# A change to a kernel

A Trainium2 kernel in raw Bass. Each change is traced through the code before it is run; then its result is given, and at the end why.

## The inputs

The reference program's inputs, by name, type and shape:

~~~text
x: float32 [2, 1024, 256]
ctx_1024: float32 [2, 154, 256]
mask_BxS2_bf1: bool [2, 154]
mask_Bx1xSxS2_if1: int32 [2, 1, 1024, 154]
L0_attn_W_DKV: float32 [256, 64]
L0_attn_W_UK: float32 [64, 256]
L0_attn_W_UV: float32 [64, 256]
L0_attn_W_UQ: float32 [256, 256]
L0_attn_W_O: float32 [256, 256]
L0_xattn_gm: float32 [256]
L0_xattn_bm: float32 [256]
L0_xattn_gl: float32 [256]
L0_xattn_bl: float32 [256]
L0_xattn_Wq: float32 [256, 1024]
L0_xattn_Wk: float32 [256, 1024]
L0_xattn_Wv: float32 [256, 1024]
L0_xattn_Wo: float32 [1024, 256]
L0_ffn_router_w: float32 [256, 8]
L0_ffn_router_b: float32 [8]
L0_ffn_expert_w: float32 [8, 256, 256]
L0_ffn_expert_b: float32 [8, 256]
L1_attn_Wqkv: float32 [768, 256]
L1_attn_bqkv: float32 [768]
L1_attn_Wproj: float32 [256, 256]
L1_attn_bproj: float32 [256]
L1_xattn_Wq: float32 [256, 256]
L1_xattn_bq: float32 [256]
L1_xattn_Wk: float32 [256, 256]
L1_xattn_bk: float32 [256]
L1_xattn_Wv: float32 [256, 256]
L1_xattn_bv: float32 [256]
L1_xattn_Wo: float32 [256, 256]
L1_xattn_bo: float32 [256]
L1_ffn_w_gate: int32 [768, 256]
L1_ffn_w_up: int32 [768, 256]
L1_ffn_w_down: int32 [256, 768]
L2_attn_in_proj_w: float32 [256, 1024]
L2_attn_conv_w: float32 [512, 4]
L2_attn_conv_b: float32 [512]
L2_attn_x_proj_w: float32 [512, 48]
L2_attn_dt_proj_w: float32 [16, 512]
L2_attn_dt_proj_b: float32 [512]
L2_attn_A_log: float32 [512, 16]
L2_attn_D: float32 [512]
L2_attn_out_proj_w: float32 [512, 256]
L2_attn_ln_g: float32 [256]
L2_attn_ln_b: float32 [256]
L2_attn_ff_w1: float32 [256, 1024]
L2_attn_ff_b1: float32 [1024]
L2_attn_ff_w2: float32 [1024, 256]
L2_attn_ff_b2: float32 [256]
L2_xattn_w_sim: float32 [768]
L2_xattn_b_sim: float32 [1]
L2_xattn_W_qv: float32 [1024, 256]
L2_xattn_b_qv: float32 [256]
L2_ffn_ln1_w: float32 [256]
L2_ffn_ln2_w: float32 [256]
L2_ffn_wq: float32 [256, 256]
L2_ffn_wk: float32 [256, 256]
L2_ffn_wv: float32 [256, 256]
L2_ffn_wo: float32 [256, 256]
L2_ffn_gate_w: float32 [8, 256]
L2_ffn_w1: float32 [8, 512, 256]
L2_ffn_w2: float32 [8, 256, 512]
L2_ffn_w3: float32 [8, 512, 256]
L3_attn_W_DQ: float32 [128, 16]
L3_attn_W_UQ: float32 [16, 128]
L3_attn_W_DKV: float32 [256, 16]
L3_attn_W_UKV: float32 [32, 256]
L3_attn_W_QR: float32 [64, 16]
L3_attn_W_KR: float32 [64, 16]
L3_attn_W_O: float32 [16, 16]
L3_attn_q_norm_w: float32 [16]
L3_attn_k_norm_w: float32 [16]
L3_xattn_Wq: float32 [256, 256]
L3_xattn_Wk: float32 [256, 256]
L3_xattn_Wv: float32 [256, 256]
L3_xattn_Wo: float32 [256, 256]
L3_xattn_bo: float32 [256]
L3_ffn_wq: float32 [256, 256]
L3_ffn_bq: float32 [256]
L3_ffn_wk: float32 [256, 256]
L3_ffn_bk: float32 [256]
L3_ffn_wv: float32 [256, 256]
L3_ffn_bv: float32 [256]
L3_ffn_wo: float32 [256, 256]
L3_ffn_bo: float32 [256]
L3_ffn_ln1_g: float32 [256]
L3_ffn_ln1_b: float32 [256]
L3_ffn_ln2_g: float32 [256]
L3_ffn_ln2_b: float32 [256]
L3_ffn_wr: float32 [256, 8]
L3_ffn_w1: float32 [8, 256, 1024]
L3_ffn_b1: float32 [8, 1024]
L3_ffn_w2: float32 [8, 1024, 256]
L3_ffn_b2: float32 [8, 256]
~~~

## The kernel

This version passes the check below. Parts that the changes do not touch are left out, as marked.

~~~python
from contextlib import ExitStack
import numpy as np
import concourse.bass as bass
from concourse import mybir
F32 = mybir.dt.float32
BF16 = mybir.dt.bfloat16
I32 = mybir.dt.int32
U8 = mybir.dt.uint8
F32R = mybir.dt.float32r
ALU = mybir.AluOpType
ACT = mybir.ActivationFunctionType
AX = mybir.AxisListType
NEG = -1e30
S = 1024
NT = 16
KC = 154
D = 256
QH = 96
QM = 98
# ... lines 20 to 25 stand in the diff
        self.sem, self.unit, self.n, self.at = sem, unit, 0, {}
class Step:
    def __init__(self, inst):
        self.inst = inst
    def then_inc(self, mark, key):
        if self.inst is None:
            assert key not in mark.at, key
            mark.n += mark.unit
            mark.at[key] = mark.n
        else:
            self.inst.then_inc(mark.sem, mark.unit)
class Engine:
    def __init__(self, real, own):
        self.real, self.own, self.past = real, own, {}
    def wait_ge(self, mark, key):
        if self.real is not None and self.past.get(id(mark), 0) < mark.at[key]:
            self.past[id(mark)] = mark.at[key]
            self.real.wait_ge(mark.sem, mark.at[key])
# ... lines 44 to 51 left out
    def matmul(self, *a, **k):
        return Step(self.real and self.real.matmul(*a, **k))
    def transpose(self, *a, **k):
        return Step(self.real and self.real.transpose(*a, **k))
    def activation(self, *a, **k):
        return Step(self.real and self.real.activation(*a, **k))
    def tensor_tensor(self, *a, **k):
        return Step(self.real and self.real.tensor_tensor(*a, **k))
    def tensor_scalar(self, *a, **k):
        return Step(self.real and self.real.tensor_scalar(*a, **k))
    def scalar_tensor_tensor(self, *a, **k):
        return Step(self.real and self.real.scalar_tensor_tensor(*a, **k))
# ... lines 64 to 67 left out
    def tensor_copy(self, *a, **k):
        return Step(self.real and self.real.tensor_copy(*a, **k))
# ... lines 70 to 82 left out
        return Step(self.real and self.real.indirect_dma_start(*a, **k))
def bc(ap, shape):
    return ap.broadcast_to(list(shape))
class Heap:
    def __init__(self, view, lo, hi):
        self.view, self.lo, self.hi, self.at = view, lo, hi, lo
# ... lines 89 to 95 stand in the diff
        self.at = self.lo
# ... lines 97 to 105 stand in the diff
        self.split_scratch = False
        self.mm = Mark(ctx.enter_context(nc.semaphore("s_pe_results")))
        self.av = Mark(ctx.enter_context(nc.semaphore("s_act_results")))
        self.vv = Mark(ctx.enter_context(nc.semaphore("s_dve_results")))
        self.gv = Mark(ctx.enter_context(nc.semaphore("s_pool_results")))
        self.marks = [self.mm, self.av, self.vv, self.gv]
        self.loads = {}
        self.fixed = Heap(self.view, 0, 10000)
        self.WA = Heap(self.view, 10000, 16300)
        self.WB = [Heap(self.view, 16300, 18400), Heap(self.view, 18400, 20500)]
        self.scr = Heap(self.view, LOW, TOT)
        take = self.fixed.take
        self.X = take([NT, D])
        self.XNT = take([2, 2048])
# ... lines 120 to 126 left out
        self.ones = take([128])
        self.identb = take([128], BF16)
        self.maskS = take([128], BF16)
        self.maskT = take([128], BF16)
        self.W = {}
        dram = lambda name, rows: nc.dram_tensor(name, (rows, D), F32, kind="Internal").ap()
# ... lines 133 to 146 stand in the diff
        names = "abcd"[:len(dims)]
        return ap.rearrange(f"p ({' '.join(names)}) -> p {' '.join(names)}", **{k: v for k, v in zip(names, dims)})
    def load(self, name):
        if name not in self.loads:
            self.loads[name] = Mark(self.ctx.enter_context(self.nc.semaphore(name)), 16)
        return self.loads[name]
class Stage:
    def pe(self, e):
        pass
    def act(self, e):
        pass
    def dve(self, e):
        pass
    def pool(self, e):
        pass
    def sp(self, e):
        pass
# ... lines 164 to 169 stand in the diff
        if self.n > 1024:
            e.dma_start(self.to[:, 0:half], self.src[:, 0:half]).then_inc(self.ready, "half")
            e.dma_start(self.to[:, half:self.n], self.src[:, half:self.n]).then_inc(self.ready, "all")
        else:
            e.dma_start(self.to, self.src).then_inc(self.ready, "all")
class Norm(Stage):
    def __init__(self, K, tag, src, xn, mul=None, add=None, eps=1e-5, twice=False, heap=None):
        self.K, self.tag, self.src, self.xn, self.mul, self.add, self.eps, self.twice = K, tag, src, xn, mul, add, eps, twice
        heap = heap or K.scr
        at = heap.at
        self.st = [(heap.take([NT, 6]), heap.take([NT, 2]), heap.take([NT]), heap.take([NT])) for _ in range(2 if twice else 1)]
        heap.at = at
    def dve(self, e):
        vv, av, tag = self.K.vv, self.K.av, self.tag
        for r, (st, mv, sd, rs) in enumerate(self.st):
            src = self.src if r == 0 else self.xn
            def root(g):
                s_ = slice(4 * g, 4 * g + 4)
                for i in range(4 * g, 4 * g + 4):
                    e.bn_stats(st[:, i, :], src[:, i, :]).then_inc(vv, (tag, r, "bn", i))
# ... lines 190 to 193 left out
                e.tensor_scalar(sd[:, s_], mv[:, s_, 1], self.eps, None, ALU.add).then_inc(vv, (tag, r, "var", g))
            def scale(g):
                s_ = slice(4 * g, 4 * g + 4)
                e.wait_ge(av, (tag, r, "sd", g))
                e.reciprocal(rs[:, s_], sd[:, s_]).then_inc(vv, (tag, r, "rs", g))
                e.wait_ge(vv, (tag, r, "rs", g))
                for i in range(4 * g, 4 * g + 4):
                    e.tensor_scalar(self.xn[:, i, :], src[:, i, :], mv[:, i, 0:1], rs[:, i:i + 1], ALU.subtract,
                                    ALU.mult).then_inc(vv, (tag, r, "xn", i))
            if r == 1:
                e.wait_ge(vv, (tag, 0, "xn", NT - 1))
            root(0)
            root(1)
            for g in range(4):
                scale(g)
                if g + 2 < 4:
                    root(g + 2)
    def act(self, e):
        vv, av, mm, tag = self.K.vv, self.K.av, self.K.mm, self.tag
        for r, (st, mv, sd, rs) in enumerate(self.st):
            for g in range(4):
                e.wait_ge(vv, (tag, r, "var", g))
                e.activation(sd[:, 4 * g:4 * g + 4], sd[:, 4 * g:4 * g + 4], ACT.Sqrt).then_inc(av, (tag, r, "sd", g))
        self.turned(e)
    def turned(self, e):
        K, tag = self.K, self.tag
        for k in range(4):
            for c in range(2):
                e.wait_ge(K.mm, (tag, "turn", k, c))
                dst, src = K.XNT[:, c, 512 * k:512 * k + 512], K.PS[:, 2 * k + c, :]
                if self.mul is None:
                    e.activation(dst, src, ACT.Copy).then_inc(K.av, (tag, "T", k, c))
                elif self.add is None:
                    e.activation(dst, src, ACT.Copy, scale=self.mul(c)).then_inc(K.av, (tag, "T", k, c))
                else:
                    e.activation(dst, src, ACT.Identity, scale=self.mul(c), bias=self.add(c)).then_inc(K.av, (tag, "T", k, c))
    def pe(self, e):
        K, tag = self.K, self.tag
        r = len(self.st) - 1
        for k in range(4):
            for c in range(2):
                for j in range(4):
                    i = 4 * k + j
                    e.wait_ge(K.vv, (tag, r, "xn", i))
                    t = e.transpose(K.PS[:, 2 * k + c, 128 * j:128 * j + 128], self.xn[:, i, 128 * c:128 * c + 128], K.ident)
                t.then_inc(K.mm, (tag, "turn", k, c))
    def all(self, e):
        e.wait_ge(self.K.av, (self.tag, "T", 3, 1))
class Rms(Norm):
    def __init__(self, K, tag, src, xn, mul, eps):
        self.K, self.tag, self.src, self.xn, self.mul, self.add, self.eps = K, tag, src, xn, mul, None, eps
        heap = K.scr
        at = heap.at
        self.sq, self.ms, self.sd, self.rs = heap.take([2, D]), heap.take([NT]), heap.take([NT]), heap.take([NT])
        self.st = [None]
        heap.at = at
    def act(self, e):
        K, tag = self.K, self.tag
        def root(g):
            for i in range(4 * g, 4 * g + 4):
                if i >= 2:
                    e.wait_ge(K.av, (tag, "ms", i - 2))
                e.activation(self.sq[:, i % 2, :], self.src[:, i, :], ACT.Square, accum_out=self.ms[:, i:i + 1]).then_inc(K.av, (tag, "ms", i))
        root(0)
        root(1)
        for g in range(4):
            s_ = slice(4 * g, 4 * g + 4)
            e.wait_ge(K.vv, (tag, "var", g))
            e.activation(self.sd[:, s_], self.sd[:, s_], ACT.Sqrt).then_inc(K.av, (tag, "sd", g))
# ... lines 263 to 265 left out
    def dve(self, e):
        K, tag = self.K, self.tag
        def root(g):
            s_ = slice(4 * g, 4 * g + 4)
            e.wait_ge(K.av, (tag, "ms", 4 * g + 3))
            e.tensor_scalar(self.sd[:, s_], self.ms[:, s_], 1.0 / D, self.eps, ALU.mult, ALU.add).then_inc(K.vv, (tag, "var", g))
        root(0)
        root(1)
        for g in range(4):
            s_ = slice(4 * g, 4 * g + 4)
            e.wait_ge(K.av, (tag, "sd", g))
            e.reciprocal(self.rs[:, s_], self.sd[:, s_]).then_inc(K.vv, (tag, "rs", g))
            e.wait_ge(K.vv, (tag, "rs", g))
            for i in range(4 * g, 4 * g + 4):
                e.tensor_scalar(self.xn[:, i, :], self.src[:, i, :], self.rs[:, i:i + 1], None, ALU.mult).then_inc(K.vv, (tag, 0, "xn", i))
            if g + 2 < 4:
                root(g + 2)
class Project(Stage):
    def __init__(self, K, tag, O, wo, dst):
        self.K, self.tag, self.O, self.wo, self.dst = K, tag, O, wo, dst
    def pe(self, e):
        K, tag = self.K, self.tag
        def turn(k):
# ... lines 289 to 309 left out
    def act(self, e):
        K, tag = self.K, self.tag
        for k in range(4):
            for c in range(2):
                e.wait_ge(K.mm, (tag, "turn", k, c))
                e.activation(K.XNT[:, c, 512 * k:512 * k + 512], K.PS[:, (2 * k + c) % 4, :], ACT.Copy).then_inc(K.av, (tag, "T", k, c))
    def dve(self, e):
        K, tag = self.K, self.tag
# ... lines 318 to 322 left out
                e.tensor_tensor(v, K.PS[:, 4 + 2 * (k % 2) + g, :].rearrange("p (k c) -> p k c", k=2), v, ALU.add).then_inc(K.vv, (tag, "sum", k, g))
class AddBias(Stage):
    def __init__(self, K, tag, dst, bias, ready=None):
        self.K, self.tag, self.dst, self.bias, self.ready = K, tag, dst, bias, ready
    def pool(self, e):
        if self.ready is not None:
            e.wait_ge(self.ready, "all")
        for k in range(4):
            v = self.dst[:, 4 * k:4 * k + 4, :]
            e.tensor_tensor(v, v, bc(self.bias.unsqueeze(1), [128, 4, D]), ALU.add).then_inc(self.K.gv, (self.tag, k))
class Meet(Stage):
    def __init__(self, K, name):
        self.K, self.name = K, name
    def pe(self, e):
        e.meet(self.K.marks, self.name)
    act = dve = pool = sp = pe
class Attention(Stage):
# ... lines 340 to 342 left out
        self.K, self.tag, self.KV, self.causal = K, tag, KV, causal
        scr = K.scr
# ... lines 345 to 390 left out
        for at, _, p in line:
# ... lines 392 to 425 left out
        K, tag = self.K, self.tag
# ... lines 427 to 456 left out
    def qkv(self, e, s, w, ps):
        K = self.K
# ... lines 459 to 461 left out
        if hk and not hq:
            k0 = KC * b + 128 * t
            src, lo, hi = (lambda c: K.ctxT[:, c, k0:k0 + rows]), 128, 384
        else:
            src, lo, hi = (lambda c: K.XNT[:, c, r0:r0 + 128]), 0, 384 if hk else 128
# ... lines 467 to 470 left out
        K, tag, PS = self.K, self.tag, self.K.PS
# ... lines 472 to 522 left out
        _, u, i, half = p
# ... lines 524 to 531 left out
    def pe_scores(self, e, n, jj):
        K, tag, PS = self.K, self.tag, self.K.PS
# ... lines 534 to 537 left out
        lo = self.first_query(u, t)
# ... lines 539 to 553 left out
    def pe_values(self, e, n):
        K, tag = self.K, self.tag
# ... lines 556 to 558 left out
        lo = self.first_query(u, t)
# ... lines 560 to 579 left out
    def act_piece(self, e, p):
        K, tag, PS = self.K, self.tag, self.K.PS
        if p[0] == "split":
# ... lines 583 to 588 left out
            lo, hi = (0 if hq else 1), (2 if hk else 1)
            if self.bias is None:
# ... lines 591 to 595 left out
                if not self.has_post:
                    if n >= 3:
                        e.wait_ge(K.gv, (tag, "parts", *self.worked(n - 3)))
                    scale = {"scale": self.mask[2][:, 8 * b + t:8 * b + t + 1]} if self.mask is not None and hq else {}
# ... lines 600 to 629 left out
    def turned(self, p):
        _, s, w, z = p
        t, rows = self.work[w][0:2]
        dst = (self.qS if z == 0 else self.kS)[s % 2]
        pb = self.K.PS[:, self.bank(p), :].bitcast(BF16).rearrange("p (h n) -> p h n", h=8)
        return dst[0:QM, :, 128 * t:128 * t + rows], pb[0:QM, :, 0:rows]
# ... lines 636 to 639 left out
    def act(self, e):
        K, tag, PS = self.K, self.tag, self.K.PS
# ... lines 642 to 644 left out
        for n, (u, t) in enumerate(self.steps):
            rows = min(128, self.KV - 128 * t)
            lo = self.first_query(u, t)
            if n >= 2:
                e.wait_ge(K.mm, (tag, "pv", n - 2))
            for jj in range(2):
                e.wait_ge(K.mm, (tag, "score", n, jj))
                e.activation(self.P[n % 2][0:rows, 2 * jj:2 * jj + 2, lo:512], PS[0:rows, 2 * jj:2 * jj + 2, lo:512], ACT.Exp,
                             scale=0.25).then_inc(K.av, (tag, "exp", n, jj))
# ... lines 654 to 659 left out
        K, tag = self.K, self.tag
# ... lines 661 to 664 left out
    def parts(self, e, p, ps):
        K, tag = self.K, self.tag
        _, s, w = p
# ... lines 668 to 670 left out
        lo, hi = (0 if hq else 1), (2 if hk else 1)
# ... lines 672 to 678 left out
    def dve_piece(self, e, p):
        K, tag, PS = self.K, self.tag, self.K.PS
        if p[0] == "split":
# ... lines 682 to 685 left out
            lo, hi = (0 if hq else 1), (2 if hk else 1)
# ... lines 687 to 746 left out
    def fill(self, e):
        K, tag = self.K, self.tag
# ... lines 749 to 751 left out
        full, part = self.KV // 128, self.KV % 128
# ... lines 753 to 762 left out
    def pool_piece(self, e, p):
        K, tag = self.K, self.tag
        if p[0] != "split":
            return
        _, s, w = p
# ... lines 768 to 770 left out
        lo, hi = (0 if hq else 1), (2 if hk else 1)
# ... lines 772 to 779 left out
                e.tensor_copy(self.slot(ST, rows, 1, [5]), a[0:rows, 1]).then_inc(K.gv, (tag, "hi", s, w))
# ... lines 781 to 796 left out
    def pool(self, e):
        for p in self.first:
            self.pool_piece(e, p)
        for pieces in self.slots:
            for p in pieces:
                self.pool_piece(e, p)
class Fill(Stage):
    def __init__(self, att):
        self.att = att
    def pool(self, e):
        self.att.fill(e)
class Wait(Stage):
    def __init__(self, load, engines):
        self.load, self.engines = load, engines
# ... lines 811 to 813 left out
    def act(self, e):
        if "act" in self.engines:
            e.wait_ge(self.load, "all")
    def dve(self, e):
        if "dve" in self.engines:
            e.wait_ge(self.load, "all")
    def pool(self, e):
        if "pool" in self.engines:
            e.wait_ge(self.load, "all")
# ... lines 823 to 831 left out
    def __init__(self, K):
        self.K = K
        self.c, self.x, self.t = K.load("d_const"), K.load("d_x"), K.load("d_ctx")
    def sp(self, e):
        K = self.K
# ... lines 837 to 842 left out
        K = self.K
# ... lines 844 to 853 left out
    def act(self, e):
        e.wait_ge(self.x, "all")
        e.wait_ge(self.t, "all")
    def pool(self, e):
        e.wait_ge(self.c, "all")
        e.wait_ge(self.x, "all")
        e.wait_ge(self.t, "all")
# ... lines 861 to 873 left out
    def __init__(self, K, tag, dkv, ckv):
        self.K, self.tag, self.dkv, self.ckv = K, tag, dkv, ckv
    def pe(self, e):
        K = self.K
# ... lines 878 to 881 left out
    def act(self, e):
        K = self.K
        for k in (0, 2):
            e.wait_ge(K.mm, (self.tag, k))
            e.activation(self.ckv[32 * k:32 * k + 64, 0:512], K.PS[0:64, k, :], ACT.Copy).then_inc(K.av, (self.tag, k))
    def dve(self, e):
        K = self.K
        for k in (1, 3):
            e.wait_ge(K.mm, (self.tag, k))
            e.tensor_copy(self.ckv[32 * k - 32:32 * k + 32, 512:1024], K.PS[0:64, k, :]).then_inc(K.vv, (self.tag, k))
# ... lines 892 to 900 left out
    def __init__(self, K, tag):
        self.K, self.tag = K, tag
        take = K.scr.take
        self.l = take([NT, 8])
        self.mx, self.p, self.s, self.r = take([NT]), take([NT, 8]), take([NT]), take([NT])
    def pe_logits(self, e, wr, bias):
        K = self.K
# ... lines 908 to 915 left out
        K = self.K
# ... lines 917 to 920 left out
        K, vv, tag = self.K, self.K.vv, self.tag
# ... lines 922 to 925 left out
        e.tensor_reduce(self.s, self.p, AX.X, ALU.add).then_inc(vv, (tag, "sum"))
# ... lines 927 to 935 left out
        vv, key = self.K.vv, lambda k: (self.tag, what, k)
# ... lines 937 to 946 left out
class TopOne(Stage):
    def __init__(self, K):
        self.K, self.w = K, K.W[2]
# ... lines 950 to 956 left out
        take = K.scr.take
# ... lines 958 to 963 left out
        K, PS = self.K, self.K.PS
# ... lines 965 to 992 left out
    def act(self, e):
        K = self.K
        self.router.act_softmax(e)
        for k in range(4):
# ... lines 997 to 999 left out
            e.activation(self.GT[0:8, k % 2], K.PS[0:8, k % 2, :].rearrange("p (j n) -> p j n", j=4), ACT.Copy).then_inc(K.av, ("2 GT", k))
    def dve(self, e):
        K, X, G, PS = self.K, self.K.X, self.G, self.K.PS
# ... lines 1003 to 1014 left out
        for i in range(NT):
            for e2 in range(4):
                n = 4 * i + e2
                e.wait_ge(K.mm, ("2 experts", n))
                for k in range(2):
                    if e2 > 0 or k > 0:
                        e.wait_ge(K.vv, ("2 sum", n, 0) if k else ("2 sum", n - 1, 1))
                    e.scalar_tensor_tensor(out=X[:, i, :], in0=PS[:, n % 8, 256 * k:256 * k + 256], scalar=G[:, i, 2 * e2 + k:2 * e2 + k + 1],
                                           in1=X[:, i, :], op0=ALU.mult, op1=ALU.add).then_inc(K.vv, ("2 sum", n, k))
def stages_2(K):
    st = TopOne(K)
    xn = K.scr.take([NT, D])
    return [Norm(K, "n2", K.X, xn), Meet(K, "n2"), st]
class BatchAttention(Stage):
    def __init__(self, K):
        self.K, self.w = K, K.W[3]
# ... lines 1031 to 1033 left out
        take = K.scr.take
# ... lines 1035 to 1044 left out
    def pe(self, e):
        K, PS = self.K, self.K.PS
        e.wait_ge(self.w.ready, "all")
        for i in range(8):
            for b in range(2):
                for z in range(2):
                    bank = 4 * (i % 2) + 2 * b + z
                    lo, hi = (0, 512) if z == 0 else (512, 768)
                    if i >= 2:
                        e.wait_ge(K.vv, ("3 qkv", i - 2, b, z))
                    for c in range(2):
                        t = e.matmul(PS[:, bank, 0:hi - lo], K.XNT[:, c, b * S + 128 * i:b * S + 128 * i + 128], self.wqkv[:, c, lo:hi],
                                     start=c == 0, stop=c == 1)
                    t.then_inc(K.mm, ("3 qkv", i, b, z))
    def act(self, e):
        for i in range(8):
            e.wait_ge(self.K.vv, ("3 s-max", i))
            e.activation(self.ex[i % 2], self.sc[i % 2], ACT.Exp, scale=0.25).then_inc(self.K.av, ("3 exp", i))
    def dve(self, e):
        K, PS, vv = self.K, self.K.PS, self.K.vv
        e.wait_ge(self.rows_ready, "all")
        for i in range(8):
# ... lines 1067 to 1070 left out
            for b in range(2):
                for z in range(2):
                    lo, hi = (0, 512) if z == 0 else (512, 768)
                    e.wait_ge(K.mm, ("3 qkv", i, b, z))
                    e.tensor_tensor(qk[:, b, lo:hi], PS[:, 4 * x + 2 * b + z, 0:hi - lo], self.rows[:, lo:hi], ALU.add).then_inc(vv, ("3 qkv", i, b, z))
# ... lines 1076 to 1084 left out
            e.tensor_tensor(sc, sc, bc(mx.unsqueeze(2), [128, 2, 2, 16]), ALU.subtract).then_inc(vv, ("3 s-max", i))
            e.wait_ge(K.av, ("3 exp", i))
            e.tensor_tensor(mx, ex[:, :, 0, :], ex[:, :, 1, :], ALU.add).then_inc(vv, ("3 sum", i))
            e.wait_ge(vv, ("3 sum", i))
            e.reciprocal(mx, mx).then_inc(vv, ("3 1/sum", i))
            e.wait_ge(vv, ("3 1/sum", i))
# ... lines 1091 to 1100 left out
        K = self.K
# ... lines 1102 to 1108 left out
def stages_3(K):
    st = BatchAttention(K)
    return [Norm(K, "n3", K.X, st.O), Meet(K, "n3"), AddBias(K, "bias3", K.X, st.rows[:, 768:1024], st.rows_ready), st,
            Meet(K, "a3"), Project(K, "o3", st.O, st.wo, K.X)]
class Row(Stage):
    def __init__(self, K, name, n, heap=None):
        self.to, self.src, self.ready = (heap or K.scr).take([n]), K.ins[name], K.load(f"d_{name}")
    def sp(self, e):
        e.dma_start(self.to, self.src).then_inc(self.ready, "all")
def stages_4(K):
    w = K.W[4]
    row = Row(K, "pk4r", 1024)
    att = Attention(K, "a4", KC, False)
    att.wq = segments_of(w.to[:, 0:1536])
    att.bias = row.to[:, 0:768].rearrange("p (s n) -> p s n", s=2)
# ... lines 1124 to 1151 stand in the diff
                    e.wait_ge(K.vv, (tag, "sum", k - 2, i2))
# ... lines 1153 to 1210 stand in the diff
        self.ct = K.view(big.ct_at, [4, D])
        take = K.scr.take
        self.mk, self.mk8 = take([308]), take([308 // 4 + 1])
        self.st, self.mv, self.sd, self.rs = take([4, 6]), take([4, 2]), take([4]), take([4])
        self.ready = K.load("d_ctx1")
    def act(self, e):
        K, g = self.K, self.big
        e.wait_ge(K.vv, "1 ctx var")
        e.activation(self.sd, self.sd, ACT.Sqrt).then_inc(K.av, "1 ctx sd")
        for i in range(4):
# ... lines 1221 to 1223 left out
            for c in range(2):
                k0 = KC * b + 128 * z
                e.activation(g.fT[:, c, k0:k0 + rows], K.PS[:, i, 128 * c:128 * c + rows], ACT.Identity, scale=g.g[:, 2, c:c + 1],
                             bias=g.g[:, 3, c:c + 1]).then_inc(K.av, ("1 ctx", i, c))
    def dve(self, e):
        K, g, ct = self.K, self.big, self.ct
# ... lines 1230 to 1246 left out
        for i in range(4):
            e.tensor_scalar(ct[:, i, :], ct[:, i, :], self.mv[:, i, 0:1], self.rs[:, i:i + 1], ALU.subtract, ALU.mult).then_inc(K.vv, ("1 ctx xn", i))
    def pe(self, e):
        K = self.K
        for i in range(4):
            rows = 128 if i % 2 == 0 else 26
            e.wait_ge(K.vv, ("1 ctx xn", i))
# ... lines 1254 to 1256 left out
class BigRows(Stage):
    def __init__(self, K, big, ctx):
        self.K, self.big = K, big
        self.ct, self.mk8, self.ready = ctx.ct, ctx.mk8, ctx.ready
    def sp(self, e):
        K, ctx = self.K, self.K.ins["ctx"]
# ... lines 1263 to 1268 left out
        K, g = self.K, self.big
# ... lines 1270 to 1287 left out
class BigCross(Stage):
# ... lines 1289 to 1293 left out
        self.K = K
# ... lines 1295 to 1300 left out
        at = 0
        self.hi, self.lo = ([], []), ([], [])
# ... lines 1303 to 1307 left out
        take = K.scr.take
# ... lines 1309 to 1355 left out
        self.banks, self.before = {}, {}
# ... lines 1357 to 1390 left out
        K = self.K
# ... lines 1392 to 1406 left out
    def pe_piece(self, e, p):
        K, PS = self.K, self.K.PS
# ... lines 1409 to 1411 left out
        if p[0] == "proj":
# ... lines 1413 to 1415 left out
            for c in range(2):
                src = K.XNT[:, c, b * S + at:b * S + at + n] if at < S else self.fT[:, c, KC * b:KC * b + KC]
                m = e.matmul(self.bank(p)[:, 0:n], (self.wk if z else self.wq)[:, c, 128 * j:128 * j + 128], src, start=c == 0, stop=c == 1)
            m.then_inc(K.mm, p)
        elif p[0] == "v":
            _, pr, i = p
            b, j = pr // 8, pr % 8
            for t in range(4 * i, min(4 * i + 4, 10)):
                n = self.rows[t]
                for c in range(2):
                    src = K.XNT[:, c, b * S + 128 * t:b * S + 128 * t + 128] if t < 8 else self.fT[:, c, KC * b + 128 * (t - 8):KC * b + 128 * (t - 8) + n]
# ... lines 1427 to 1451 left out
        K, PS = self.K, self.K.PS
        _, pr, i = p
# ... lines 1454 to 1471 left out
        K, PS = self.K, self.K.PS
# ... lines 1473 to 1483 left out
        K = self.K
# ... lines 1485 to 1500 left out
        K = self.K
# ... lines 1502 to 1522 left out
        K = self.K
# ... lines 1524 to 1559 left out
        K, PS = self.K, self.K.PS
# ... lines 1561 to 1576 left out
        K, PS, X = self.K, self.K.PS, self.K.X
# ... lines 1578 to 1617 left out
        K = self.K
# ... lines 1619 to 1632 left out
        K = self.K
# ... lines 1634 to 1637 left out
        K = self.K
# ... lines 1639 to 1671 left out
        K = self.K
# ... lines 1673 to 1685 left out
def stages_1(K):
    K.split_scratch = True
    K.scr.at = LOW + RRW
# ... lines 1689 to 1691 left out
    K.scr.at = big.xn_at
    xn = K.scr.take([NT, D])
    K.scr.at = end
    norm = Norm(K, "n1", K.X, xn, mul=lambda c: big.g[:, 0, c:c + 1], add=lambda c: big.g[:, 1, c:c + 1], twice=True)
    K.split_scratch = False
    both = ("pe", "act", "dve", "pool")
    return [Wait(K.W[1][0].ready, both), Wait(K.W[1][1].ready, both), BigRows(K, big, ctx), norm, Meet(K, "n1"), ctx, Meet(K, "ctx1"), big]
class Mamba(Stage):
    passes = 4
    def __init__(self, K):
        self.K = K
        wa = K.W[6][0].to
        at = 0
# ... lines 1705 to 1715 left out
        take = K.scr.take
# ... lines 1717 to 1744 left out
        K, b = self.K, sq % 2
# ... lines 1746 to 1750 left out
        K, PS = self.K, self.K.PS
# ... lines 1752 to 1759 left out
        K, PS = self.K, self.K.PS
# ... lines 1761 to 1785 left out
        K = self.K
# ... lines 1787 to 1792 left out
        K = self.K
# ... lines 1794 to 1801 left out
        K = self.K
# ... lines 1803 to 1818 left out
        K = self.K
# ... lines 1820 to 1829 left out
        K = self.K
# ... lines 1831 to 1838 left out
    def pe_out(self, e, sq, tiles, on):
        K, PS = self.K, self.K.PS
        def turn(i):
# ... lines 1842 to 1864 left out
        K = self.K
# ... lines 1866 to 1879 left out
        K = self.K
# ... lines 1881 to 1906 left out
        K, PS = self.K, self.K.PS
# ... lines 1908 to 1920 left out
        K, PS = self.K, self.K.PS
# ... lines 1922 to 1939 left out
        K = self.K
# ... lines 1941 to 1944 left out
        K = self.K
# ... lines 1946 to 1964 left out
        K = self.K
# ... lines 1966 to 1970 left out
        K = self.K
# ... lines 1972 to 1978 left out
        K = self.K
# ... lines 1980 to 1989 left out
        K = self.K
# ... lines 1991 to 2018 left out
        K, cw = self.K, self.cw
# ... lines 2020 to 2032 left out
    def dve_parts(self, e, sq):
        K, bcs, rbc, mid = self.K, self.bcs, self.rbc, self.mid
        for half in range(2):
            s_ = self.half(half)
            src = K.PS[32:64, 4 + half, :]
# ... lines 2038 to 2049 left out
        K = self.K
# ... lines 2051 to 2057 left out
        K = self.K
# ... lines 2059 to 2064 left out
    def dve_du(self, e, sq, half):
        K, s_ = self.K, self.half(half)
# ... lines 2067 to 2071 left out
    def dve_y(self, e, sq, half):
        K, s_ = self.K, self.half(half)
# ... lines 2074 to 2078 left out
        K = self.K
# ... lines 2080 to 2085 left out
    def dve_out(self, e, sq, tiles, own):
        K = self.K
        b = sq % 2
        def turned(i):
            o = self.MO[:, 8 * b + 7 - i, :]
            e.wait_ge(K.mm, ("6 turn", sq, i))
            e.tensor_tensor(o, o, K.PS[:, 6 + i % 2, 0:256], ALU.add).then_inc(K.vv, ("6 turned", sq, i))
# ... lines 2093 to 2103 left out
        K = self.K
# ... lines 2105 to 2108 left out
        K = self.K
# ... lines 2110 to 2117 left out
        K = self.K
# ... lines 2119 to 2131 left out
        K = self.K
# ... lines 2133 to 2156 left out
        K = self.K
# ... lines 2158 to 2167 left out
class Gelu(Stage):
    def __init__(self, K, tag, nf, w1, w2, b1):
        self.K, self.tag, self.nf, self.w1, self.w2, self.b1 = K, tag, nf, w1, w2, b1
        self.hT = [K.scr.take([nf, 512]) for _ in range(2)]
    def pe(self, e):
        K, tag, PS, nf = self.K, self.tag, self.K.PS, self.nf
        def down(k):
# ... lines 2175 to 2196 left out
    def act(self, e):
        K, tag, nf = self.K, self.tag, self.nf
# ... lines 2199 to 2204 left out
    def dve(self, e):
        K, tag, X = self.K, self.tag, self.K.X
        for k in range(4):
            for i2 in range(2):
                v = X[:, 4 * k + 2 * i2:4 * k + 2 * i2 + 2, :]
                e.wait_ge(K.mm, (tag, "down", k, i2))
                e.tensor_tensor(v, K.PS[:, 4 + (2 * k + i2) % 4, :].rearrange("p (k c) -> p k c", k=2), v, ALU.add).then_inc(K.vv, (tag, "sum", k, i2))
def stages_6(K):
    w, wb = K.W[6]
    at = K.scr.at
    first = Norm(K, "n6", K.X, K.scr.take([NT, D]))
    K.scr.at = at
    m = Mamba(K)
    K.scr.at = at
    xn = K.scr.take([NT, D])
    fw2 = wb.to.rearrange("p (c n) -> p c n", c=8)
    norm = Norm(K, "n6b", m.MO, xn, mul=lambda c: m.lg[:, c:c + 1], add=lambda c: m.lb[:, c:c + 1])
# ... lines 2222 to 2227 left out
        self.K = K
# ... lines 2229 to 2232 left out
        take = K.scr.take
# ... lines 2234 to 2249 left out
        K, PS = self.K, self.K.PS
# ... lines 2251 to 2281 left out
        K, PS = self.K, self.K.PS
# ... lines 2283 to 2298 left out
        K, PS, vv = self.K, self.K.PS, self.K.vv
# ... lines 2300 to 2326 left out
    def pool(self, e):
        K = self.K
        e.wait_ge(K.vv, "7 ml")
        e.partition_all_reduce(self.M, self.ml, 128, bass.bass_isa.ReduceOp.max).then_inc(K.gv, "7 M")
class FusedLoads(Stage):
    def __init__(self, K, fused):
        self.K, self.f = K, fused
    def sp(self, e):
        K, f = self.K, self.f
# ... lines 2336 to 2340 left out
    def pool(self, e):
        K, f = self.K, self.f
        e.memset(f.ct, 0.0).then_inc(K.gv, "7 zero ct")
        for x in range(2):
            e.memset(f.PT[x], 0.0).then_inc(K.gv, ("7 zero PT", x))
class FusedOut(Stage):
    def __init__(self, K, fused):
        self.K, self.f = K, fused
    def pe(self, e):
        K, f, PS = self.K, self.f, self.K.PS
# ... lines 2351 to 2366 left out
    def act(self, e):
        K, f = self.K, self.f
        for k in range(4):
            for c in range(2):
                e.wait_ge(K.mm, ("7 hqT", k, c))
                e.activation(f.hqT[:, c, 512 * k:512 * k + 512], K.PS[:, 2 * k + c, :], ACT.Copy).then_inc(K.av, ("7 hqT", k, c))
    def dve(self, e):
        K, f, X = self.K, self.f, self.K.X
# ... lines 2375 to 2380 left out
    def pool(self, e):
        K, f = self.K, self.f
        e.wait_ge(K.av, ("7 hqT", 3, 0))
        e.tensor_tensor(f.prod[:, 0, :], K.XNT[:, 0, :], f.hqT[:, 0, :], ALU.mult).then_inc(K.gv, "7 prod")
# ... lines 2385 to 2391 left out
        self.K, self.tag, self.ohs = K, tag, ohs
        take = K.scr.take
# ... lines 2394 to 2399 left out
        K = self.K
# ... lines 2401 to 2406 left out
        K, tag, vv = self.K, self.tag, self.K.vv
# ... lines 2408 to 2430 left out
    def __init__(self, K, tag, there, bound, back, back_bound):
        self.K, self.tag, self.there, self.bound, self.back, self.back_bound = K, tag, there, bound, back, back_bound
        self.zeroed, self.out = K.load(f"d_zero{tag}"), K.load(f"d_scatter{tag}")
        self.home = [[K.load(f"d_gather{tag}_{z}_{k}") for k in range(4)] for z in range(2)]
        self.pieces = there.shape[0] // 512
# ... lines 2436 to 2450 left out
        vv = self.K.vv
# ... lines 2452 to 2460 left out
    def __init__(self, K, tag, H):
        self.K, self.tag, self.H = K, tag, H
    def dve(self, e):
        for k in (0, 2):
            v = self.K.X[:, 4 * k:4 * k + 4, :]
            e.tensor_tensor(v, v, self.H[:, 4 * k:4 * k + 4, :], ALU.add).then_inc(self.K.vv, (self.tag, k))
    def pool(self, e):
        for k in (1, 3):
            v = self.K.X[:, 4 * k:4 * k + 4, :]
            e.tensor_tensor(v, v, self.H[:, 4 * k:4 * k + 4, :], ALU.add).then_inc(self.K.gv, (self.tag, k))
class Zero(Stage):
    def __init__(self, K, rows, zt):
        self.K, self.rows, self.zt = K, rows, zt
    def pool(self, e):
        e.memset(self.zt, 0.0).then_inc(self.K.gv, (self.rows.tag, "zt"))
# ... lines 2476 to 2478 left out
class TopTwo(Stage):
    blocks = 23
    def __init__(self, K, H, rows, norm, xn):
        self.K, self.H, self.rows, self.norm, self.xn = K, H, rows, norm, xn
# ... lines 2483 to 2485 left out
        take = K.scr.take
# ... lines 2487 to 2502 left out
        self.hT = [take([4, 256]) for _ in range(2)]
        self.sg = [take([256]) for _ in range(2)]
# ... lines 2505 to 2508 left out
        K = self.K
# ... lines 2510 to 2526 left out
        K = self.K
# ... lines 2528 to 2545 left out
    def pe(self, e):
        K, PS = self.K, self.K.PS
# ... lines 2548 to 2562 left out
        def down(j):
# ... lines 2564 to 2593 left out
        K, PS = self.K, self.K.PS
# ... lines 2595 to 2612 left out
        K, PS, vv = self.K, self.K.PS, self.K.vv
# ... lines 2614 to 2660 left out
        def turned(j):
            bk = 4 + j % 2
            e.wait_ge(K.mm, ("8 XT", j))
            if j >= 2:
                e.wait_ge(K.mm, ("8 up", j - 2, 3))
            for c in range(2):
                e.tensor_scalar(self.XT[j % 2][:, c, :], PS[:, bk, 256 * c:256 * c + 256], self.l2[:, c:c + 1], None, ALU.mult).then_inc(vv, ("8 XT", j, c))
# ... lines 2668 to 2691 left out
    xn = K.scr.take([NT, D])
    norm = Rms(K, "n8b", H, xn, lambda c: l2[:, c:c + 1], 1e-5)
# ... lines 2694 to 2720 left out
    def __init__(self, K, att):
        self.K, self.att = K, att
        self.sq = [att.P[0][:, x, :].rearrange("p (s n) -> p s n", s=2) for x in range(2)]
        self.sd = att.P[1].rearrange("p a b -> p (a b)")[:, 0:NT * 32]
# ... lines 2725 to 2766 left out
    def __init__(self, K, att):
        self.K, self.att = K, att
# ... lines 2769 to 2783 left out
    def act(self, e):
        K = self.K
        for k in range(4):
            for c in range(2):
                e.wait_ge(K.mm, ("9 OT", k, c))
                e.activation(K.XNT[:, c, 512 * k:512 * k + 512], K.PS[:, 2 * k + c, :], ACT.Copy).then_inc(K.av, ("9 OT", k, c))
    def dve(self, e):
        K, X = self.K, self.K.X
        for n in range(8):
            v = X[:, 2 * n:2 * n + 2, :]
            e.wait_ge(K.mm, ("9 o", n))
            e.tensor_tensor(v, K.PS[:, n, :].rearrange("p (k c) -> p k c", k=2), v, ALU.add).then_inc(K.vv, ("9 X", n))
# ... lines 2796 to 2808 left out
    def __init__(self, K, b1, row):
        self.K, self.b1, self.row = K, b1, row
        self.ready = K.load("d_p10")
# ... lines 2812 to 2819 left out
    def __init__(self, K, b1, an, mq, mT):
        self.K, self.b1, self.an, self.mq, self.mT = K, b1, an, mq, mT
# ... lines 2822 to 2844 left out
    def act(self, e):
        K = self.K
        for k in range(4):
            e.wait_ge(K.mm, ("10 mT", k, 0))
            e.activation(self.mT[:, 0, 512 * k:512 * k + 512], K.PS[:, 2 * k, 0:256].bitcast(BF16), ACT.Copy).then_inc(K.av, ("10 mT", k, 0))
# ... lines 2850 to 3035 left out
        def turned(x):
            for c in range(2):
                e.wait_ge(K.mm, ("11 XT", x, c))
                if x >= 4:
                    e.wait_ge(K.mm, ("11 up", x - 4, 7))
                e.tensor_scalar(K.XNT[:, c, 512 * (x % 4):512 * (x % 4) + 512], PS[:, 6 + c, :], self.lw[:, 2, c:c + 1], self.lw[:, 3, c:c + 1],
                                ALU.mult, ALU.add).then_inc(vv, ("11 XT", x, c))
# ... lines 3043 to 3067 left out
    def __init__(self, moe):
        self.moe = moe
# ... lines 3070 to 3073 left out
def stages_11(K):
    w = K.W[11]
    K.WA.clear()
    H = K.WA.take([NT, D])
# ... lines 3078 to 3096 left out
    def __init__(self, K):
        self.K, self.ready = K, K.load("d_out")
# ... lines 3099 to 3288 left out
~~~

## The check

Each version is built for the chip and then run in the instruction-level simulator with its race detector on. The run must end, and the outputs must be finite and agree with the reference within bounds. A version can fail by a data race, a semaphore race, a deadlock, NaN or inf, wrong values, a read of memory that it has not written, or a refusal by the build. The simulator fills memory that was never written with NaN and refuses most reads of bytes that still belong to an earlier tile.

## Change 1, to the kernel above

~~~diff
--- before.py
+++ after.py
@@ -20,6 +20,7 @@
 LOW = 20500
 TOT = 53200
 RRW = 13212
+QBW = 20480
 ENGINES = ("pe", "act", "dve", "pool", "sp")
 class Mark:
     def __init__(self, sem, unit=1):
@@ -89,7 +90,7 @@
     def take(self, dims, dt=F32, p0=0, p1=128):
         n = int(np.prod(dims))
         off = self.at
-        self.at += n if dt in (F32, I32) else (n + 1) // 2
+        self.at += n if dt in (F32, I32, F32R) else (n + 1) // 2
         assert self.at <= self.hi, (self.at, self.hi)
         return self.view(off, dims, dt, p0, p1)
     def clear(self):
@@ -97,9 +98,13 @@
 class Kernel:
     def __init__(self, nc, ctx, ins, out):
         self.nc, self.ctx, self.ins, self.out = nc, ctx, ins, out
+        with nc.sbuf_tensor("QA", [128, LOW], F32R) as QA:
+            self.QA = QA
         self.AR = ctx.enter_context(nc.sbuf_tensor("AR", [128, LOW], F32))
         with nc.sbuf_tensor("SC", [128, TOT - LOW], F32) as SC:
             self.SC = SC
+        with nc.sbuf_tensor("QB", [128, QBW], F32R) as QB:
+            self.QB = QB
         self.RR = ctx.enter_context(nc.sbuf_tensor("RR", [128, RRW], F32R))
         self.SC1 = ctx.enter_context(nc.sbuf_tensor("SC1", [128, TOT - LOW - RRW], F32))
         self.PS = ctx.enter_context(nc.psum_tensor("PS", [128, 8, 512], F32))
@@ -133,14 +138,16 @@
         self.xg8, self.yg8, self.xg, self.yg = dram("xg8", 6144), dram("yg8", 5888), dram("xg", 4096), dram("yg", 4096)
     def view(self, off, dims, dt=F32, p0=0, p1=128):
         n = int(np.prod(dims))
-        words = n if dt in (F32, I32) else n // 2
+        words = n if dt in (F32, I32, F32R) else n // 2
         if off < LOW:
             ap = self.AR[p0:p1, off:off + words]
         elif not self.split_scratch:
             ap = self.SC[p0:p1, off - LOW:off - LOW + words]
         else:
             ap = self.SC1[p0:p1, off - LOW - RRW:off - LOW - RRW + words]
-        if dt != F32:
+        if dt == F32R:
+            ap = self.QA[p0:p1, off:off + words] if off < LOW else self.QB[p0:p1, off - LOW:off - LOW + words]
+        elif dt != F32:
             ap = ap.bitcast(dt)
         if len(dims) == 1:
             return ap
@@ -164,6 +171,7 @@
 class Weights(Stage):
     def __init__(self, K, heap, name, dt=F32):
         self.n = K.ins[name].shape[1]
+        self.at = heap.at
         self.to, self.src, self.ready = heap.take([self.n], dt), K.ins[name], K.load(f"d_{name}")
     def sp(self, e):
         half = (self.n + 1) // 2
@@ -1124,28 +1132,51 @@
     return [row, Fill(att), Norm(K, "n4", K.X, att.O), Wait(w.ready, ("pe",)), Wait(row.ready, ("dve", "pool")), Meet(K, "n4"),
             AddBias(K, "bias4", K.X, row.to[:, 768:1024]), att, Meet(K, "a4"),
             Project(K, "o4", att.O, rows_of(w.to[:, 1536:2048]), K.X)]
-class Dequant(Stage):
+class NormParts(Norm):
+    def __init__(self, K, tag, src, xn):
+        heap = K.scr
+        self.hi, self.lo = heap.take([2, 2048], F32R), heap.take([2, 2048], F32R)
+        super().__init__(K, tag, src, xn)
+    def turned(self, e):
+        K, tag = self.K, self.tag
+        for k in range(4):
+            for c in range(2):
+                e.wait_ge(K.mm, (tag, "turn", k, c))
+                e.activation(self.hi[:, c, 512 * k:512 * k + 512], K.PS[:, 2 * k + c, :], ACT.Copy).then_inc(K.av, (tag, "hi", k, c))
+    def dve(self, e):
+        K, tag = self.K, self.tag
+        super().dve(e)
+        for k in range(4):
+            for c in range(2):
+                s_ = slice(512 * k, 512 * k + 512)
+                e.wait_ge(K.av, (tag, "hi", k, c))
+                e.tensor_tensor(self.lo[:, c, s_], K.PS[:, 2 * k + c, :], self.hi[:, c, s_].bitcast(F32), ALU.subtract).then_inc(K.vv, (tag, "lo", k, c))
+class Whole(Stage):
     def __init__(self, K, w):
-        self.K, self.w = K, w
+        self.K, self.w, self.to = K, w, K.view(w.at, [w.n], F32R)
     def dve(self, e):
-        wf = self.w.to.bitcast(F32)
         e.wait_ge(self.w.ready, "all")
         for k in (0, 2):
             s_ = slice(1536 * k, 1536 * k + 1536)
-            e.tensor_scalar(wf[:, s_], self.w.to[:, s_], 1.0 / 127.0, None, ALU.mult).then_inc(self.K.vv, ("dequant", k))
-    def pool(self, e):
+            e.tensor_copy(self.to[:, s_], self.w.to[:, s_]).then_inc(self.K.vv, ("whole", k))
+    def act(self, e):
         s_ = slice(1536, 3072)
         e.wait_ge(self.w.ready, "all")
-        e.tensor_scalar(self.w.to.bitcast(F32)[:, s_], self.w.to[:, s_], 1.0 / 127.0, None, ALU.mult).then_inc(self.K.gv, ("dequant", 1))
+        e.activation(self.to[:, s_], self.w.to[:, s_], ACT.Copy).then_inc(self.K.av, ("whole", 1))
 class Swiglu(Stage):
-    def __init__(self, K, tag, nf, wg, wu, wd):
-        self.K, self.tag, self.nf, self.wg, self.wu, self.wd = K, tag, nf, wg, wu, wd
-        self.hT = [K.scr.take([nf, 512]) for _ in range(2)]
-        self.sg = [K.scr.take([512]) for _ in range(2)]
+    unit = 1.0 / 127.0
+    def __init__(self, K, tag, nf, norm, h, wg, wu, wd):
+        self.K, self.tag, self.nf, self.norm, self.wg, self.wu, self.wd = K, tag, nf, norm, wg, wu, wd
+        take = K.scr.take
+        self.h = h
+        self.sg = [take([512]) for _ in range(2)]
+        self.full = [take([512]) for _ in range(2)]
     def pe(self, e):
-        K, tag, PS, nf = self.K, self.tag, self.K.PS, self.nf
+        K, tag, PS, nf, x = self.K, self.tag, self.K.PS, self.nf, self.norm
         def down(k):
-            e.wait_ge(K.vv, (tag, "h", k, nf - 1))
+            e.wait_ge(K.vv, (tag, "lo", k, nf - 1))
+            if k == 0:
+                e.wait_ge(K.vv, (x.tag, "lo", 3, 1))
             for i2 in range(2):
                 b = 4 + (2 * k + i2) % 4
                 if k >= 2:
@@ -1153,58 +1184,84 @@
                 for z in range(2):
                     i = 2 * i2 + z
                     for f in range(nf):
-                        t = e.matmul(PS[:, b, 256 * z:256 * z + 256], self.hT[k % 2][:, f, 128 * i:128 * i + 128], self.wd(f),
-                                     start=f == 0, stop=f == nf - 1)
+                        for p in range(2):
+                            t = e.matmul(PS[:, b, 256 * z:256 * z + 256], self.h[k % 2][p][:, f, 128 * i:128 * i + 128], self.wd(f),
+                                         start=f + p == 0, stop=f == nf - 1 and p == 1)
                 t.then_inc(K.mm, (tag, "down", k, i2))
+        e.wait_ge(K.vv, ("whole", 2))
+        e.wait_ge(K.av, ("whole", 1))
         for k in range(4):
+            e.wait_ge(K.vv, (x.tag, "lo", k, 1))
             for f in range(nf):
                 n = nf * k + f
                 y = f % 2
+                if n == 1:
+                    e.wait_ge(K.vv, (x.tag, "lo", 1, 1))
                 for z, w in ((0, self.wg), (1, self.wu)):
                     if n >= 2:
-                        e.wait_ge(K.av, (tag, "silu", n - 2)) if z == 0 else e.wait_ge(K.vv, (tag, "h", *divmod(n - 2, nf)))
+                        e.wait_ge(K.av, (tag, "silu", n - 2)) if z == 0 else e.wait_ge(K.vv, (tag, "h", n - 2))
                     for c in range(2):
-                        t = e.matmul(PS[:, 2 * y + z, :], w(f, c), K.XNT[:, c, 512 * k:512 * k + 512], start=c == 0, stop=c == 1)
+                        for p, part in enumerate((x.hi, x.lo)):
+                            t = e.matmul(PS[:, 2 * y + z, :], w(f, c), part[:, c, 512 * k:512 * k + 512], start=c + p == 0, stop=c + p == 2)
                     t.then_inc(K.mm, (tag, "up", n, z))
             if k > 0:
                 down(k - 1)
         down(3)
     def act(self, e):
-        K, tag = self.K, self.tag
-        for n in range(4 * self.nf):
-            y = n % self.nf % 2
+        K, tag, nf = self.K, self.tag, self.nf
+        def high(n):
+            k, f = divmod(n, nf)
+            if k >= 2:
+                e.wait_ge(K.mm, (tag, "down", k - 2, 1))
+            e.wait_ge(K.vv, (tag, "h", n))
+            e.activation(self.h[k % 2][0][:, f, :], self.full[n % 2], ACT.Copy).then_inc(K.av, (tag, "hi", n))
+        for n in range(4 * nf):
+            y = n % 2
             e.wait_ge(K.mm, (tag, "up", n, 0))
             if n >= 2:
-                e.wait_ge(K.vv, (tag, "h", *divmod(n - 2, self.nf)))
-            e.activation(self.sg[y], K.PS[:, 2 * y, :], ACT.Silu).then_inc(K.av, (tag, "silu", n))
+                e.wait_ge(K.vv, (tag, "h", n - 2))
+            e.activation(self.sg[y], K.PS[:, 2 * (n % nf % 2), :], ACT.Silu, scale=self.unit).then_inc(K.av, (tag, "silu", n))
+            if n > 0:
+                high(n - 1)
+        high(4 * nf - 1)
     def dve(self, e):
         K, tag, X, nf = self.K, self.tag, self.K.X, self.nf
         def summed(k):
             for i2 in range(2):
                 v = X[:, 4 * k + 2 * i2:4 * k + 2 * i2 + 2, :]
                 e.wait_ge(K.mm, (tag, "down", k, i2))
-                e.tensor_tensor(v, K.PS[:, 4 + (2 * k + i2) % 4, :].rearrange("p (k c) -> p k c", k=2), v, ALU.add).then_inc(K.vv, (tag, "sum", k, i2))
-        for k in range(4):
-            for f in range(nf):
-                n = nf * k + f
-                y = f % 2
-                if k >= 2:
-                    e.wait_ge(K.mm, (tag, "down", k - 2, 1))
-                e.wait_ge(K.mm, (tag, "up", n, 1))
-                e.wait_ge(K.av, (tag, "silu", n))
-                e.tensor_tensor(self.hT[k % 2][:, f, :], K.PS[:, 2 * y + 1, :], self.sg[y], ALU.mult).then_inc(K.vv, (tag, "h", k, f))
-            if k > 0:
+                e.scalar_tensor_tensor(out=v, in0=K.PS[:, 4 + (2 * k + i2) % 4, :].rearrange("p (k c) -> p k c", k=2), scalar=self.unit, in1=v,
+                                       op0=ALU.mult, op1=ALU.add).then_inc(K.vv, (tag, "sum", k, i2))
+        def low(n):
+            k, f = divmod(n, nf)
+            e.wait_ge(K.av, (tag, "hi", n))
+            e.tensor_tensor(self.h[k % 2][1][:, f, :], self.full[n % 2], self.h[k % 2][0][:, f, :].bitcast(F32), ALU.subtract).then_inc(K.vv, (tag, "lo", k, f))
+        for n in range(4 * nf):
+            k, f = divmod(n, nf)
+            e.wait_ge(K.mm, (tag, "up", n, 1))
+            e.wait_ge(K.av, (tag, "silu", n))
+            if n >= 2:
+                e.wait_ge(K.vv, (tag, "lo", *divmod(n - 2, nf)))
+            e.scalar_tensor_tensor(out=self.full[n % 2], in0=K.PS[:, 2 * (f % 2) + 1, :], scalar=self.unit, in1=self.sg[n % 2],
+                                   op0=ALU.mult, op1=ALU.mult).then_inc(K.vv, (tag, "h", n))
+            if n > 0:
+                low(n - 1)
+            if k > 0 and f == 3:
                 summed(k - 1)
+        low(4 * nf - 1)
         summed(3)
 def stages_5(K):
     w = K.W[5]
-    wf = w.to.bitcast(F32)
-    wg = wf[:, 0:1536].rearrange("p (c n) -> p c n", c=2)
-    wu = wf[:, 1536:3072].rearrange("p (c n) -> p c n", c=2)
-    wd = wf[:, 3072:4608].rearrange("p (f n) -> p f n", f=6)
-    xn = K.scr.take([NT, D])
-    return [Dequant(K, w), Norm(K, "n5", K.X, xn), Meet(K, "n5"),
-            Swiglu(K, "ffn5", 6, lambda f, c: wg[:, c, 128 * f:128 * f + 128], lambda f, c: wu[:, c, 128 * f:128 * f + 128], lambda f: wd[:, f, :])]
+    whole = Whole(K, w)
+    wg = whole.to[:, 0:1536].rearrange("p (c n) -> p c n", c=2)
+    wu = whole.to[:, 1536:3072].rearrange("p (c n) -> p c n", c=2)
+    wd = whole.to[:, 3072:4608].rearrange("p (f n) -> p f n", f=6)
+    take = K.scr.take
+    h = [[take([6, 512], F32R) for _ in range(2)] for _ in range(2)]
+    norm = NormParts(K, "n5", K.X, K.view(K.scr.at + 8352, [NT, D]))
+    take([160 + NT * D])
+    return [whole, norm,
+            Swiglu(K, "ffn5", 6, norm, h, lambda f, c: wg[:, c, 128 * f:128 * f + 128], lambda f, c: wu[:, c, 128 * f:128 * f + 128], lambda f: wd[:, f, :])]
 class CrossNorm(Stage):
     def __init__(self, K, big):
         self.K, self.big = K, big
~~~

### Trace

1. The hunks in order.
 - `QBW = 20480`.
 - `take` and `view` count F32R as one word per element.
 - `Kernel` gains `QA` [128, 20500] and `QB` [128, 20480], both F32R and each opened and closed on the spot.
 - `view` sends F32R to `QA` below `LOW`, otherwise to `QB`.
 - `Weights` records `self.at`.
 - `Dequant` (DVE and Pool) becomes `Whole` (DVE and ACT). `NormParts` evacuates the turn banks as `hi` and `lo`.
 - `Swiglu` uses split operands, new `full` buffers and `h`, and keys "h", "hi", "lo". It scales by 1/127.
 - `stages_5` lays out scratch anew and drops `Meet(K, "n5")`.

2. Placement of `QA` and `QB`. `QA` closes before `AR` opens, so both start at the same base. `SC`, `QB` and `RR` each begin directly after `AR`, because `SC` and `QB` are closed before the next one opens. Word offset `off - LOW` therefore names the same bytes in `SC` and `QB`. At most one of the aliases is open at a time, and `AR` plus `QB` is smaller than `AR` plus `SC`. The peak stays at 53200 words, or 212800 bytes; the Trainium skill's SBUF page gives about 208 KiB (212992 bytes) usable. `SC` is likewise accessed after its `with` has closed.

3. Scratch sums, with `scr.at` at L (its clear between blocks is left out; L = 20500 is what `QBW` fits).
 - `h`: 4 × 6 × 512 = 12288 words, so L+0 to L+12288.
 - The argument `K.scr.at + 8352` is evaluated before the constructor runs, giving xn at L+20640.
 - `hi` and `lo`: 2 × 4096, to L+20480, exactly `QBW`.
 - `Norm` takes 96+32+16+16 = 160 words, to L+20640, then restores `at` to L+20480.
 - `take([160 + NT * D])` advances to L+24736, covering the statistics and xn.
 - `sg` and `full`: 2048 words, to L+26784, below 32700.
 Nothing overlaps and no F32R slice exceeds `QB`.

4. `Whole`. Is the view on the weight's bytes? `self.at = heap.at` stands before `heap.take`, so `w.at` is the start. The old code's `w.to.bitcast(F32)` with the same indices up to 4608 shows a 4-byte weight. Each copy is exactly in place: DVE does 0:1536 and 3072:4608, ACT does 1536:3072. The skill's VectorE page warns about partial overlap in 2-port mode; here every element is written at its own address, so a half never touches the other half's unread source. Both engines wait for `w.ready`. PE waits `("whole", 2)` on vv, which counts past `("whole", 0)`, and `("whole", 1)` on av. All three thirds are therefore there, under the F32R name, before the first matmul. Integers up to 127 survive any F32R rounding; the scale moved elsewhere is tested in step 10.

5. `NormParts`. `Norm.act` ends in `self.turned(e)`, now the override, writing `hi` after `("n5", "turn", k, c)`. DVE waits `("n5", "hi", k, c)` and reads the same bank, so ACT and DVE never read one bank together. That matters because the PSUM page says even read against read collides. The subtract has one PSUM input and one SBUF input, both fp32; its F32R output is in SBUF. The override has no "T" keys; only `all` asks for one, and no printed stage-5 line calls `all`.

6. Without the Meet, can a matmul hit a turn bank still being read? Norm fills banks 2k+c, all eight. Up n=0 writes banks 0 and 1 after `(x.tag, "lo", 0, 1)`, whose DVE read followed ACT's. Up n=1 writes banks 2 and 3 after the added `(x.tag, "lo", 1, 1)`. n=2 returns to banks 0 and 1 behind `silu 0` and `h 0`. `down(0)` writes banks 4 and 5 after `(x.tag, "lo", 3, 1)`, which also frees 6 and 7 for `down(1)`. The suspicion closes on those three waits. The `hi` and `lo` operands of block k are covered too, since DVE awaited `hi` before incrementing `lo`.

7. Accumulation flags. Up: c,p order is (0,0), (0,1), (1,0), (1,1); `start=c + p == 0` is true once, and `stop=c + p == 2` only last. Down: start at f=0,p=0, stop at f=5,p=1. The z=1 group starts after z=0 has finished in the same bank, so its cleared bits cost no partial sum. Both operands of each matmul are F32R and outputs are at most 512 fp32, one bank.

8. Swiglu buffers by hand.
 - n=0: silu writes `sg[0]`, DVE writes `full[0]`. n=1: silu 1, `high(0)` after `h 0`; DVE `h 1`, `low(0)` after `hi 0`.
 - n=2: silu 2 overwrites `sg[0]` after `h 0`. DVE overwrites `full[0]` after `("lo", 0, 0)`, which follows ACT's read in `high(0)` as well as its own.
 - The read of `full` in `low(n-1)` on the same engine is ordered: ACT waited `h n-1`, DVE waited `hi n-1`.
 - n=12 (k=2): `high(12)` reuses `h[0][0]` after `("down", 0, 1)`; `low(12)` follows `hi 12`, so `h[0][1]` is freed too.
 - n=23: `low(23)` and `high(23)` run after the loops, giving `("lo", 3, 5)` for `down(3)`.
 Banks: nf=6 is even, so `n % nf % 2` and `f % 2` both equal n%2. ACT reads 2y while DVE reads 2y+1. Each up bank is rewritten only after its reader at n-2.

9. Does `summed(k-1)` inside DVE at f=3 create a cycle? At n=9 (k=1) DVE has issued `h 9` and `low(8)`, then waits for `down(0)`. PE issues `down(0)` after up 11. Up 10 needs silu 8 and h 8; up 11 needs silu 9 and h 9. ACT reaches silu 9 with h 7 and then `high(8)` with h 8, all issued. `down(0)` needs `lo (0,5)`, issued at n=6. So PE proceeds and DVE is released. At k=3, `summed(2)` waits at n=21; up 23 needs h 21, already issued, and `down(2)` needs `lo (2,5)` from n=18 and a sum wait on k=0. `high(12)` waits `down(0)`, issued before up 12. `down(3)` needs `lo (3,5)`, before which DVE awaits nothing later than up 23 and `down(2)`. No cycle. The line under `if k >= 2:` in `down` is quoted as `(tag, "sum", k - 2, i2)`, which frees the reused bank.

10. Values. `Silu(scale*in)` with 1/127 restores the gate; `scalar=self.unit` restores up before the product and down before the residual add. hi plus lo carries the rounding error of both activations into the product. One question remains: whether ACT accepts an int32 input for Copy. The Trainium skill does not name it; its PSUM access table says any dtype for ScalarE reads there, and ScalarE computes in fp32. No printed line refuses it, but this is residual risk, as are F32R writes by ACT and DVE.

11. Other effects of dropping the Meet. At entry, DVE's Norm follows `Project.dve`, and each transpose waits on xn from DVE, so stage 4's PSUM reads are behind it. ACT writes `hi` only after turns. At exit, block 4 opens with `Row` DMA and `Fill` on scratch after block 3 ends in `Project`, so some boundary ordering must exist outside these lists; it is left out. Keys are distinct, tag "n5" against "ffn5", and each mark is raised by one engine.

12. Weighed: no fault found. The riskiest access is the matmul into a bank that the split evacuation still reads, closed by `e.wait_ge(K.vv, (x.tag, "lo", 1, 1))` and its two companions. The remaining doubt is a build refusal over dtypes, or ordering in left-out lines. The forecast is a pass.

Verdict before the run: it passes the check (chance of passing: 81 in 100).

### Result

The version passed the check. It also gave the right result on a Trainium2 chip.

## Why change 1 passed

A near version failed with a data race:

~~~text
RaceCondition: Single-core race (core 0)
WRITE(SC) without proper synchronization with prior op WRITE(SC) which is Activation instruction #1163, but this WRITE is only synchronized with Activation instructions through #1162.
Prior Instruction I-32413 : ACT Activation wait:S[s_dve_results]>=2319 out=[dt.float32@SC_set+20612:[[32700, 128], [1, 4]]] in=[dt.float32@SC_set+20612:[[32700, 128], [1, 4]], 0, 1, 0] func=ActivationFunctionType.Sqrt  update:S[s_act_results]++1
[cut]
~~~

From that version to this one:

~~~diff
--- before.py
+++ after.py
@@ -1259,7 +1259,6 @@
     take = K.scr.take
     h = [[take([6, 512], F32R) for _ in range(2)] for _ in range(2)]
-    norm = NormParts(K, "n5", K.X, K.view(K.scr.at + 8192, [NT, D]))
-    take([NT, D])
-    take([NT, 10])
+    norm = NormParts(K, "n5", K.X, K.view(K.scr.at + 8352, [NT, D]))
+    take([160 + NT * D])
     return [whole, norm,
             Swiglu(K, "ffn5", 6, norm, h, lambda f, c: wg[:, c, 128 * f:128 * f + 128], lambda f, c: wu[:, c, 128 * f:128 * f + 128], lambda f: wd[:, f, :])]
~~~

The easiest break is the scratch layout. With the base at `LOW`, `h` ends at word 12288 and `hi` and `lo` end at 20480. `Norm` then takes 160 words of statistics, up to 20640, and gives them back with `heap.at = at`. Here xn is placed by hand, and `K.view(K.scr.at + 8352, [NT, D])` starts it at 12288 + 8352 = 20640, just past the statistics.

The near version used `8192`, so xn began at 20480, on top of `st`, `mv`, `sd` and `rs`. There `sd` starts at 20480 + 96 + 32 = 20608, and its second group at 20612, exactly the `SC_set+20612` with four elements of the `Sqrt` in the message. The other write is not named. Likely it is DVE's `e.tensor_scalar(self.xn[:, i, :]` for tile 0, words 20480 to 20735: `scale(0)` waits only for the first `sd` group, which fits "through #1162" against #1163.

The deciding rule comes from the message: two writes to the same bytes by different engines need synchronization. `take([160 + NT * D])` then reserves statistics and xn together, so `sg` and `full` start at 24736.

The trace in hindsight. The forecast was right. Step 3 decided it: it placed the statistics at L+20480 to L+20640 and xn from L+20640, and the near version's address 20612 confirms the place of the statistics and the base it assumed. Step 10 left open whether ACT takes the integer weight and whether F32R writes build; the pass and the chip run settle both for this kernel. Steps 4, 10 and 11 rested partly on unprinted matter: the weight's integer dtype and range, and the ordering at the block boundaries.

To carry over. When a constructor takes scratch, restores the heap mark, and a neighbouring buffer is placed by a hand-written offset, add up every taken size, the restored ones included, and check that the offset clears them.
